# Layer-normed grouped-query attention with LoRA-merged output gate and residual

A Trainium2 kernel in raw Bass, and a series of changes to it. Each change is traced through the code, then its result is given.

The kernel walks 32 groups (4 batches times 8 key heads), each in four steps `j`, one per query head, and every engine runs its own `step(n, j)` program. Projections use seven Strassen-style products `P1` to `P7`, with each operand split into a high and a low part and three matmuls per pair of operand tiles, accumulating in two `proj_ps` banks. SP issues the loads and stores, PE does matmuls and transposes, ACT takes high parts and activations, and Pool and DVE form low parts, sums and results. The output projection is summed over 32 values of `v` per batch into `acc` (the kernel's last two `v` are taken straight from `proj_ps`), multiplied by a gate kept in `gate_dram`, and added to `xT` in the slots that `result_slots` names. Counted semaphores such as `w_ready`, `out_free`, `fin_in` and `gate_out` order all of this by hand.

## The inputs

The reference program's inputs, by name, type and shape:

~~~text
L0_attn_x: float32 [4, 512, 1024]
L0_attn_Wq: float32 [4096, 1024]
L0_attn_Wk: float32 [1024, 1024]
L0_attn_Wv: float32 [1024, 1024]
L0_attn_Wo: float32 [1024, 4096]
L0_attn_q_norm_w: float32 [128]
L0_attn_k_norm_w: float32 [128]
L0_ffn_lora_A: float32 [8, 16, 1024]
L0_ffn_lora_B: float32 [8, 1024, 16]
L0_ffn_W: float32 [1024, 1024]
L0_ffn_bias: float32 [1024]
L0_ffn_lora_weights: float32 [8]
~~~

## The kernel

This version passes the check below. Parts that the changes do not touch are left out, as marked.

~~~python
from contextlib import ExitStack
import concourse.bass as bass
from concourse import mybir
ALU = mybir.AluOpType
ACT = mybir.ActivationFunctionType
F32 = mybir.dt.float32
F32R = mybir.dt.float32r
P = 128
BATCH, S, D = 4, 512, 1024
H, HKV, HD = 32, 8, 128
G = H // HKV
NT = S // P
NK = D // P
TILE = 1024
PW = P * NT * (NT + 1) // 2
RMS_EPS, LN_EPS = 1e-6, 1e-5
LORA_SCALE = 2.0
MASKED = -1e38
NG = BATCH * HKV
NH = NG * G
NV = NH
HALF = 448
COL = {"q0": 0, "q1": 128, "k": 256, "gate": 384, "q2": 512, "q3": 640, "v": 768}
NP = 7
HW = 2 * NP
P1, P2, P6, P7, P4, P5, P3 = range(NP)
UNIT = [(P1, P2), (P6, P7), (P4,), (P5, P3)]
FRESH = (P1, P6, P4, P5)
CHAINED = {P2: P1, P7: P6, P3: P5}
FILLS = [P1, P2, P7, P4, P6, P5, P3]
FILL_AT = {P1: (0, 0), P2: (0, 512), P7: (2, 0), P4: (2, 512), P6: (2, 0), P5: (0, 0), P3: (0, 512)}
FILL_SUM = {P7: 1, P6: 2, P5: 3, P3: 4}
KEPT = [P1, P2, P3, P5, P7, P4, P6]
DIRECT = 2 * P3
ON_DVE = 2 * P7
P_AT = [P * i * (i + 1) // 2 for i in range(NT)]
PT_AT = [sum(S - P * m for m in range(k)) for k in range(NT)]
def x_fills(n, j):
    b, g = divmod(n, HKV)
    if b + 1 == BATCH:
        return []
    at = {(6, 3): range(0, 4), (7, 0): range(4, 10), (7, 1): range(10, 14)}
    return [("x", b + 1, f) for f in at.get((g, j), ())]
def ln_group(b):
    return 6 if b == 1 else 5
def unit_pieces(n, j):
    return [(n + 1, p, t) for p in UNIT[j] for t in range(2)] if n + 1 < NG else []
# ... lines 48 to 68 left out
TURNS = turn_order()
TR = {key: i for i, key in enumerate(TURNS)}
LO = {key: i for i, key in enumerate(k for k in TURNS if k[0] != "z")}
PROJS = proj_order()
PJ = {key: i for i, key in enumerate(PROJS)}
def u_count(n, p, t):
    return HW * n + 2 * p + t + 1
def u_dve_count(n, p, t):
    return 10 * n + 2 * (p - 2) + t + 1
def u_act_count(n, p, t):
    return 4 * n + 2 * p + t + 1
def build_layer(nc, x_tok, x_first, xT, wa, wo, wT, lora_a, lora_bt, lw, ffn_b, qw, kw, rel, slopes,
                ident, outT):
    with ExitStack() as ctx:
        def sb(name, shape, dt=F32):
            return ctx.enter_context(nc.sbuf_tensor(name, shape, dt))
        def ps(name):
            return ctx.enter_context(nc.psum_tensor(name, [P, 512], F32))
        def sem(name):
            return ctx.enter_context(nc.semaphore(name))
        weff = nc.dram_tensor("weff", [NK, P, TILE], F32).ap()
        wo_in = nc.dram_tensor("wo_in", [HKV * 4, P, TILE], F32).ap()
        wu = nc.dram_tensor("wu", [HKV * HW, P, 2 * HALF], F32).ap()
        gate_dram = nc.dram_tensor("gate_dram", [2 * NK, P, S], F32).ap()
# ... lines 93 to 130 left out
        prep_in, prep_bst = [sem("prep_in0"), sem("prep_in1")], [sem("prep_bst0"), sem("prep_bst1")]
        prep_tst = [sem("prep_tst0"), sem("prep_tst1")]
        w_in = [sem(f"w_in{i}") for i in range(4)]
        b_in = [sem("b_in0"), sem("b_in1")]
        gate_out = sem("gate_out")
        fin_in = [sem(f"fin_in{i}") for i in range(4)]
        fin_last = [sem(f"fin_last{i}") for i in range(4)]
        res_out = [sem(f"res_out{i}") for i in range(4)]
        u_done, w_half = sem("u_done"), sem("w_half")
        out_done, s_done, tr_done, pv_done, weff_done = (
            sem(n) for n in ("out_done", "s_done", "tr_done", "pv_done", "weff_done"))
        u_act, w_hi_done, wb_hi_done = sem("u_act"), sem("w_hi_done"), sem("wb_hi_done")
        exp_done, tr_hi, ot_hi, v_hi_done = (sem(n) for n in ("exp_done", "tr_hi", "ot_hi", "v_hi_done"))
        gate_cols = sem("gate_cols")
        sq_done, ln_done, r0_done = sem("sq_done"), sem("ln_done"), sem("r0_done")
        z_free, gate_exp, lora_hi = sem("z_free"), sem("gate_exp"), sem("lora_hi")
        ln_log, ln_r0 = sem("ln_log"), sem("ln_r0")
        w_ready, wb_ready, bias_ready, v_ready = (
            sem(n) for n in ("w_ready", "wb_ready", "bias_ready", "v_ready"))
        sum_ready, slope_ready, lora_ready, fin_done, base_done = (
            sem(n) for n in ("sum_ready", "slope_ready", "lora_ready", "fin_done", "base_done"))
        u_dve, scored, rs_ready, prob_ready, tr_free, ot_free, out_free = (
            sem(n) for n in ("u_dve", "scored", "rs_ready", "prob_ready", "tr_free", "ot_free", "out_free"))
        w_first = sem("w_first")
        newton, k_ready, q_ready = sem("newton"), sem("k_ready"), sem("q_ready")
        gate_step, gate_ready = sem("gate_step"), sem("gate_ready")
        qkw_step, qkw_ready, lora_scaled, weff_ready = (
            sem(n) for n in ("qkw_step", "qkw_ready", "lora_scaled", "weff_ready"))
        ln_stat, ln_newton, ln_ready, ln_var = (
            sem(n) for n in ("ln_stat", "ln_newton", "ln_ready", "ln_var"))
        fin_step, base_step = sem("fin_step"), sem("base_step")
        prep_t = [sem("prep_t0"), sem("prep_t1")]
        passed = sem("passed")
        CONSTS = 3
        def flat(t, f32=False):
            ap = t[:]
            if len(ap.shape) == 3:
# ... lines 168 to 175 left out
        def prep_tile(g, h, a, c):
            at = 2 * a + c
            return prep_place(g, h)[:, at * 896:at * 896 + 896].rearrange("p (k n) -> p k n", k=2)
        def wt_slot(half, k):
            if half == 1:
                return flat(xtok)[:, 512 * k:512 * k + 512]
# ... lines 182 to 184 left out
        lora_b_hi, lora_b_lo = wb_hi[:, 1, :], wb_lo[:, 1, :]
        def result_slots(b, c):
            if b + 1 == BATCH and c >= 4:
                if c == 7:
                    return e_buf[:], z_buf[:]
                place = flat(raw)[:, (c - 4) * 1024:(c - 4) * 1024 + 1024]
            else:
                place = xtok[:, c % 4, :]
            return place[:, 0:S], place[:, S:2 * S]
# ... lines 194 to 196 left out
        def need(eng, semaphore, value):
            if value > 0:
                eng.wait_ge(semaphore, value)
# ... lines 200 to 204 left out
        def _(sp):
# ... lines 206 to 223 left out
            def load_product(n, p):
                for h in range(2):
                    load_w(HW * n + 2 * p + h)
            def load_b(v):
                if not 0 <= v < NV:
                    return
                need(sp, out_done, 4 * v - 4)
                if v < 32:
                    sp.wait_ge(wo_copied, 16 * (v + 1))
                sp.dma_start(wb_lo[:, v % 2, :].bitcast(F32), wo_in[v % 32]).then_inc(b_in[v % 2], 16)
            def copy_b(v):
                if v < 32:
                    need(sp, wo_copied, 16 * v)
                    sp.dma_start(wo_in[v], wo[v]).then_inc(wo_copied, 16)
            def load_weights(g, h):
                for a in range(2):
                    for tile, src, at, width, c in ((2, 0, 0, 256, 0), (0, 0, 256, 128, 0),
                                                    (0, 128, 320, 128, 1), (4, 0, 64, 256, 1)):
                        rows = wa[g * 6 + tile + a].rearrange("p (k n) -> p k n", k=4)
                        sp.dma_start(prep_tile(g, h, a, c)[:, :, at:at + width],
                                     rows[:, 2 * h:2 * h + 2, src:src + width]
                                     ).then_inc(prep_in[h], 16)
            def load_gate_weights(g, h):
                for a in range(2):
                    rows = weff[g].rearrange("p (k n) -> p k n", k=NK)
                    k = 4 * a + 2 * h
                    sp.dma_start(prep_tile(g, h, a, 0)[:, :, 384:448], rows[:, k:k + 2, 0:64]
                                 ).then_inc(prep_in[h], 16)
                    sp.dma_start(prep_tile(g, h, a, 1)[:, :, 0:64], rows[:, k:k + 2, 64:128]
                                 ).then_inc(prep_in[h], 16)
            def store_halves(g, h):
                sp.wait_ge(prep_in[h], 192 * (g + 1) - 64)
                if g == 0:
                    sp.wait_ge(gate_cols, NK)
                place = prep_place(g, h)
                kept = wu[(g * 2 + h) * NP:(g * 2 + h) * NP + 3].rearrange("s p n -> p s n")
                sp.dma_start(kept[:, 0, :], place[:, 0:896]).then_inc(prep_bst[h], 16)
                sp.dma_start(kept[:, 1:3, :], place[:, 2 * 896:4 * 896].rearrange("p (s n) -> p s n", s=2)
                             ).then_inc(prep_bst[h], 16)
            def store_sums(g, h):
                sp.wait_ge(prep_t[h], 4 * (g + 1))
                place = prep_place(g, h)
                kept = wu[(g * 2 + h) * NP + 3:(g * 2 + h) * NP + 7].rearrange("s p n -> p s n")
                sp.dma_start(kept, place[:, 0:4 * 896].rearrange("p (s n) -> p s n", s=4)
                             ).then_inc(prep_tst[h], 16)
            def load_gate_rows(half):
                for k in range(NK):
                    sp.dma_start(wt_slot(half, k), wT[k][:, half * 512:half * 512 + 512]
                                 ).then_inc(wt_in[k], 16)
            def store_gate_rows(half):
                for k in range(NK):
                    sp.wait_ge(weff_ready, half * NK + k + 1)
                    sp.dma_start(weff.rearrange("c d (k o) -> d c k o", k=NK)[:, 4 * half:4 * half + 4, k, :],
                                 wt_slot(half, k).rearrange("p (c o) -> p c o", o=P)
                                 ).then_inc(weff_out[half], 16)
            def store_gate(n):
                b, g = divmod(n, HKV)
                sp.wait_ge(gate_ready, n + 1)
                sp.dma_start(gate_dram[b % 2 * NK + g], z_buf[:]).then_inc(gate_out, 16)
            def load_result(b, half):
                if half == 0 and b + 1 < BATCH:
                    sp.wait_ge(tr_done, TR["x", b + 1, 2 * NP - 1] + 1)
                sp.wait_ge(gate_out, 16 * (HKV * b + 4 * half + 4))
                for c in range(4 * half, 4 * half + 4):
                    x, gate = result_slots(b, c)
                    if b + 1 < BATCH or half == 0:
                        need(sp, res_out[c % 4], 16 * (2 * b + half))
                    landed = fin_last if b + 1 == BATCH and half == 1 else fin_in
                    sp.dma_start(x, xT[b * NK + c]).then_inc(landed[c % 4], 16)
                    sp.dma_start(gate, gate_dram[b % 2 * NK + c]).then_inc(landed[c % 4], 16)
            def store_result(b, half):
                for c in range(4 * half, 4 * half + 4):
                    sp.wait_ge(fin_done, b * NK + c + 1)
                    sp.dma_start(outT[b * NK + c], result_slots(b, c)[0]).then_inc(res_out[c % 4], 16)
            for t in range(NT):
                sp.dma_start(xtok[:, t, :], x_first[:, t, :]).then_inc(x0_in[t], 16)
            load_gate_rows(0)
            load_weights(0, 0)
            sp.wait_ge(lora_ready, 2)
            load_weights(0, 1)
            store_gate_rows(0)
            store_halves(0, 0)
            store_halves(0, 1)
            sp.wait_ge(tr_done, TR["x", 0, 2 * NP - 1] + 1)
            load_gate_rows(1)
            store_sums(0, 0)
            store_sums(0, 1)
            store_gate_rows(1)
            sp.wait_ge(weff_out[0], 16 * NK)
            sp.wait_ge(prep_tst[0], 16)
            sp.wait_ge(w_ready, 2 * P5 + 1 - ON_DVE)
            load_weights(1, 0)
            load_gate_weights(1, 0)
            sp.wait_ge(prep_tst[1], 16)
            sp.wait_ge(w_ready, 2 * P5 + 2 - ON_DVE)
            sp.dma_start(rel_sb[:], rel).then_inc(rel_in, 16)
            load_product(0, P3)
            store_halves(1, 0)
            copy_b(0)
            sp.wait_ge(weff_out[1], 16 * NK)
            load_weights(1, 1)
            load_gate_weights(1, 1)
            load_w(HW)
# ... lines 327 to 330 left out
            def load_x(b):
                if b == 1:
                    for h in range(2):
                        sp.wait_ge(prep_tst[h], 16 * HKV)
                else:
                    for i in range(4):
                        sp.wait_ge(res_out[i], 16 * 2 * (b - 1))
                sp.dma_start(xtok[:], x_tok[b - 1]).then_inc(x_in, 16)
            def step(n, j):
                b, g = divmod(n, HKV)
                new = n + 2 if n + 2 < HKV else None
                ending = b - 1 if g in (0, 1) and b > 0 else None
                load_b(4 * n + j - 1)
                copy_b(4 * n + j + 1)
                if j == 0:
                    if g == 1 and ending is not None:
                        store_result(ending, 1)
                    if n + 1 < HKV:
                        store_sums(n + 1, 1)
                    load_product(n + 1, P6)
                    load_product(n + 1, P7)
                    if new is not None:
                        sp.wait_ge(prep_tst[1], 16 * new)
                        load_weights(new, 0)
                        load_gate_weights(new, 0)
                    if n == 6:
                        load_x(1)
                if j == 1:
                    if new is not None:
                        store_halves(new, 0)
                    load_product(n + 1, P4)
                    if g == 0 and ending is not None:
                        store_result(ending, 0)
                    load_product(n + 1, P5)
                if j == 2:
                    if g == 0 and ending is not None:
                        load_result(ending, 1)
                    if new is not None:
                        store_sums(new, 0)
                    load_product(n + 1, P3)
                    if new is not None:
                        sp.wait_ge(prep_tst[0], 16 * (new + 1))
                        load_weights(new, 1)
                        load_gate_weights(new, 1)
                    if n + 1 == NG:
                        store_gate(n)
                        load_result(b, 0)
                        load_result(b, 1)
                if j == 3:
                    if new is not None:
                        store_halves(new, 1)
                    load_product(n + 2, P1)
                    load_product(n + 2, P2)
                    if n + 1 < NG:
                        store_gate(n)
                    if g == 3 and 0 < b < BATCH - 1:
                        load_x(b + 1)
                    if g == 7 and b + 1 < BATCH:
                        load_result(b, 0)
            for n in range(NG):
                for j in range(G):
                    step(n, j)
            load_b(NV - 1)
            store_result(BATCH - 1, 0)
            store_result(BATCH - 1, 1)
            for i in range(4):
                sp.wait_ge(res_out[i], 16 * 2 * BATCH)
            sp.wait_ge(gate_out, 16 * NG)
            for h in range(2):
                sp.wait_ge(weff_out[h], 16 * NK)
# ... lines 401 to 403 left out
        def _(pe):
            def three(out, hi_l, lo_l, hi_r, lo_r, first, last, onto=False):
                pe.matmul(out, hi_l, hi_r, start=first, stop=False, skip_group_check=onto)
                pe.matmul(out, hi_l, lo_r, start=False, stop=False, skip_group_check=onto)
                return pe.matmul(out, lo_l, hi_r, start=False, stop=last, skip_group_check=onto)
            def proj_bank(key):
                at = PJ[key]
                if at >= 2:
                    old = PROJS[at - 2]
                    if old[0] == "o" and old[1] >= NV - 2:
                        pe.wait_ge(fin_step, NK * (BATCH - 1) + 4 * (old[1] - NV + 2) + old[2] + 1)
                    elif old[0] == "o":
                        pe.wait_ge(out_free, 4 * old[1] + old[2] + 1)
                    elif old[2] == P1:
                        pe.wait_ge(u_act, u_act_count(old[1], P2, old[3]))
                    else:
                        ended = {P6: P7, P4: P4, P5: P3}[old[2]]
                        pe.wait_ge(u_dve, u_dve_count(old[1], ended, old[3]))
                return proj_ps[at % 2]
            def turn_bank(key):
                at = TR[key]
                if at >= 3:
                    old = TURNS[at - 3]
                    if old[0] == "z":
                        pe.wait_ge(z_free, old[1] + 1)
                    else:
                        pe.wait_ge(tr_free, LO[old] + 1)
                return tr_ps[at % 3]
            def piece(n, p, t):
                if p in FRESH:
                    bank = proj_bank(("u", n, p, t))
                else:
                    bank = proj_ps[PJ["u", n, CHAINED[p], t] % 2]
                    if p == P2:
                        pe.wait_ge(u_act, u_act_count(n, P1, t))
                    else:
                        pe.wait_ge(u_dve, u_dve_count(n, CHAINED[p], t))
                b, g = divmod(n, HKV)
                if g == 0 and t == 0:
                    pe.wait_ge(tr_free, LO["x", b, 2 * FILLS.index(p) + 1] + 1)
                tok = slice(t * P, t * P + P)
                for h in range(2):
                    w = HW * n + 2 * p + h
                    if t == 0 and w < ON_DVE:
                        pe.wait_ge(w_first, w + 1)
                    elif t == 0:
                        pe.wait_ge(w_ready, w + 1 - ON_DVE)
                    for i in range(2):
                        k = 2 * h + i
                        mm = three(bank[:, 0:HALF], xh[:, p, k, tok], xl[:, p, k, tok],
                                   wh[:, w % 4, i, :], wl[:, w % 4, i, :],
                                   p in FRESH and k == 0, k == 3, p in CHAINED)
                    if h == 0 and t == 1:
                        mm.then_inc(w_half, 1)
                mm.then_inc(u_done, 1)
            def turn_x(key):
                _, b, f = key
                p = FILLS[f // 2]
                row, col = FILL_AT[p]
                if p in FILL_SUM:
                    pe.wait_ge(sum_ready, 4 * b + FILL_SUM[p])
                else:
                    pe.wait_ge(ln_ready, 4 * b + (4 if p == P4 else 2))
                bank = turn_bank(key)
                for i in range(2):
                    for t in range(2):
                        c = col + (2 * (f % 2) + i) * P
                        mm = pe.transpose(bank[:, i * 256 + t * P:i * 256 + t * P + P],
                                          xtok[:, row + t, c:c + P], ident_sb[:])
                mm.then_inc(tr_done, 1)
            def turn_rows(key, col):
                bank = turn_bank(key)
                for t in range(NT):
                    mm = pe.transpose(bank[:, t * P:t * P + P], raw[:, t, col:col + P], ident_sb[:])
                mm.then_inc(tr_done, 1)
            def turn_keys(n):
                pe.wait_ge(k_ready, n + 1)
                turn_rows(("k", n), COL["k"])
# ... lines 482 to 487 left out
            def turn_probs(m, key_tiles):
                for k in key_tiles:
                    bank = turn_bank(("p", m, k))
                    for i in range(k, NT):
                        a = P_AT[i] + k * P
                        mm = pe.transpose(bank[:, i * P:i * P + P], prob[:, a:a + P], ident_sb[:])
                    mm.then_inc(tr_done, 1)
            def score_tile(m, i):
                j = m % 4
# ... lines 497 to 506 left out
            def attend(m, k):
# ... lines 508 to 511 left out
                           pT_hi[:, w], pT_lo[:, w], k == 0, k == NT - 1)
                if k == NT - 1:
                    mm.then_inc(pv_done, 1)
            def out_ready(v):
                pe.wait_ge(wb_ready, v + 1)
                pe.wait_ge(ot_free, v // 2 * 2 + 2)
            def out_proj(v, c):
                bank = proj_bank(("o", v, c))
                pair = v % 4 // 2
                for hh in range(2):
                    w = slice(hh * 512 + c * P, hh * 512 + c * P + P)
                    mm = three(bank[:], wb_hi[:, v % 2, w], wb_lo[:, v % 2, w],
                               o_hi[:, pair, hh, :], o_lo[:, pair, hh, :], hh == 0, hh == 1)
                mm.then_inc(out_done, 1)
            def merge_gate(half, k):
                n = half * NK + k
                need(pe, weff_ready, n - 2)
                a, o = slice(k * P, k * P + P), slice(half * 512, half * 512 + 512)
                three(merge_ps[n % 3][:], lora_a_hi[:, a], lora_a_lo[:, a], lora_b_hi[:, o],
                      lora_b_lo[:, o], True, True).then_inc(weff_done, 1)
            pe.wait_ge(ident_in, 16)
            for f in range(4):
                turn_x(("x", 0, f))
            pe.wait_ge(lora_ready, 2)
            for k in range(NK):
                merge_gate(0, k)
# ... lines 538 to 556 left out
            def step(n, j):
                m, v = 4 * n + j, 4 * n + j - 2
                pe.wait_ge(tr_free, LO["q", n, j] + 1)
                score_tile(m, 0)
                score_tile(m, 1)
                if m > 0:
                    attend_ready(m - 1)
                    attend(m - 1, 0)
                score_tile(m, 2)
                if m > 0:
                    attend(m - 1, 1)
                    attend(m - 1, 2)
                score_tile(m, 3)
                if m > 0:
                    attend(m - 1, 3)
                if j == 0:
                    turn_queries(n, 1)
                    turn_gate(n)
                if j == 1:
                    turn_queries(n, 2)
                    turn_queries(n, 3)
                if j == 3 and n + 1 < NG:
                    turn_keys(n + 1)
                    turn_queries(n + 1, 0)
                pieces, fills = unit_pieces(n, j), x_fills(n, j)
                for u in pieces:
                    piece(*u)
                    if fills:
                        turn_x(fills.pop(0))
                if v >= 0:
                    out_ready(v)
                    for c in range(2):
                        out_proj(v, c)
                        if fills:
                            turn_x(fills.pop(0))
                pe.wait_ge(prob_ready, m + 1)
                turn_probs(m, (0, 1, 2))
                if v >= 0:
                    out_proj(v, 2)
                turn_probs(m, (3,))
                if v >= 0:
                    out_proj(v, 3)
# ... lines 599 to 609 left out
        def _(act):
# ... lines 611 to 646 left out
            def take_piece(n, p, t):
                act.wait_ge(u_done, u_count(n, p, t))
                act.activation(raw[:, t + 2 if p == P1 else t, 0:HALF],
                               proj_ps[PJ["u", n, P1, t] % 2][:, 0:HALF], ACT.Copy).then_inc(u_act, 1)
            def squares(heads, row, turn):
                need(act, sq_done, turn - 1)
# ... lines 653 to 679 left out
            def keys_hi(n):
                take_hi(("k", n), kT_hi[:], scale=qkw[:, 0:1])
            def queries_hi(n, j):
                take_hi(("q", n, j), qT_hi[:, j % 2, :])
# ... lines 684 to 698 left out
            def head_out(m):
                act.wait_ge(pv_done, m + 1)
                act.activation(o_hi[:, m % 4 // 2, m % 2, :], ot_ps[:], ACT.Copy).then_inc(ot_hi, 1)
# ... lines 702 to 844 left out
        def _(pool):
# ... lines 846 to 852 left out
            def low_w(w):
# ... lines 854 to 856 left out
                pool.tensor_tensor(w_slot(wl, w), w_slot(wl, w, True), w_slot(wh, w), ALU.subtract
                                   ).then_inc(w_ready, 1)
            def low_product(n, p):
                for h in range(2):
                    low_w(HW * n + 2 * p + h)
            def low_b(v):
                if not 0 <= v < NV:
                    return
                pool.wait_ge(wb_hi_done, v + 1)
                pool.tensor_tensor(wb_lo[:, v % 2, :], wb_lo[:, v % 2, :].bitcast(F32), wb_hi[:, v % 2, :],
                                   ALU.subtract).then_inc(wb_ready, 1)
            def bias_of(m):
                if m >= NH:
# ... lines 870 to 872 left out
                pool.tensor_scalar(bias_sb[:, m % 2, :], rel_sb[:], slope[:, m % H:m % H + 1], None,
                                   ALU.mult).then_inc(bias_ready, 1)
            def values_lo(n):
                pool.wait_ge(v_hi_done, n + 1)
                pool.tensor_tensor(v_lo[:], raw[:, :, COL["v"]:COL["v"] + HD], v_hi[:], ALU.subtract
                                   ).then_inc(v_ready, 1)
            def x_sum(b, what):
                r11, r12 = xtok[:, 0:2, 0:512], xtok[:, 0:2, 512:1024]
                r21, r22 = xtok[:, 2:4, 0:512], xtok[:, 2:4, 512:1024]
                if what == P7:
                    pool.wait_ge(ln_ready, 4 * b + 4)
                    pool.tensor_tensor(r21, r11, r21, ALU.subtract).then_inc(sum_ready, 1)
                if what == P6:
                    pool.wait_ge(sum_ready, 4 * b + 1)
                    pool.wait_ge(tr_done, TR["x", b, 5] + 1)
                    pool.tensor_tensor(r21, r22, r21, ALU.subtract).then_inc(sum_ready, 1)
                if what == P5:
                    pool.wait_ge(sum_ready, 4 * b + 2)
                    pool.wait_ge(tr_done, TR["x", b, 1] + 1)
                    pool.tensor_tensor(r11, r21, r11, ALU.add).then_inc(sum_ready, 1)
                if what == P3:
                    pool.wait_ge(tr_done, TR["x", b, 3] + 1)
                    pool.tensor_tensor(r12, r12, r21, ALU.subtract).then_inc(sum_ready, 1)
            def weight_sums(g, h):
                b11, b12, b21, b22 = (prep_tile(g, h, a, c) for a in range(2) for c in range(2))
                c = 4 * g
                pool.wait_ge(prep_bst[h], 32 * (g + 1))
                pool.tensor_tensor(b11, b12, b11, ALU.subtract).then_inc(prep_t[h], 1)
                pool.tensor_tensor(b12, b22, b12, ALU.subtract).then_inc(prep_t[h], 1)
                pool.wait_ge(prep_t[h], c + 1)
                pool.tensor_tensor(b22, b22, b11, ALU.subtract).then_inc(prep_t[h], 1)
                pool.wait_ge(prep_t[h], c + 3)
                pool.tensor_tensor(b21, b21, b22, ALU.subtract).then_inc(prep_t[h], 1)
            pool.wait_ge(lora_hi, 1)
            pool.tensor_tensor(lora_a_lo, lora_a_raw, lora_a_hi, ALU.subtract).then_inc(lora_ready, 1)
            pool.wait_ge(lora_hi, 2)
            pool.tensor_tensor(lora_b_lo, lora_b_raw, lora_b_hi, ALU.subtract).then_inc(lora_ready, 1)
            pool.wait_ge(const_in, 16 * CONSTS)
            for i, (width, factor) in enumerate(((4, 2.0 ** -1), (8, 2.0 ** -2), (16, 2.0 ** -4))):
                need(pool, slope_ready, i)
                pool.tensor_scalar(slope[:, width:2 * width], slope[:, 0:width], factor, None, ALU.mult
                                   ).then_inc(slope_ready, 1)
            wait_alone(pool, slope_ready, 3)
            for p in (P7, P6, P5, P3):
                x_sum(0, p)
# ... lines 918 to 925 left out
            def step(n, j):
                b, g = divmod(n, HKV)
                m, v = 4 * n + j, 4 * n + j - 2
                next_x = b + 1 if b + 1 < BATCH else None
                bias_of(m + 1)
                low_b(v + 1)
                if (g, j) == (6, 3) and next_x is not None and b > 0:
                    x_sum(next_x, P7)
                if (g, j) == (7, 0) and next_x is not None:
                    x_sum(next_x, P6)
                if j == 0:
                    values_lo(n)
                if (g, j) == (7, 0) and next_x is not None:
                    x_sum(next_x, P5)
                if (g, j) == (7, 1) and next_x is not None:
                    x_sum(next_x, P3)
                if j in (1, 3) and n + 2 < HKV:
                    weight_sums(n + 2, j // 2)
                if g == 0 and b > 0 and j in (1, 3):
                    finish(b - 1, j // 2)
                low_product(*[(n + 1, P6), (n + 1, P4), (n + 1, P3), (n + 2, P1)][j])
                if (g, j) == (6, 3) and b == 0:
                    x_sum(1, P7)
                if j == 3 and n + 1 == NG:
                    for c in range(4):
                        add_base(c)
                if j != 2:
                    low_product(*[(n + 1, P7), (n + 1, P5), None, (n + 2, P2)][j])
            def add_base(c):
                x = result_slots(BATCH - 1, c)[0]
                pool.wait_ge(base_step, c + 1)
                pool.tensor_tensor(x, x, acc[:, c, :], ALU.add).then_inc(base_done, 1)
            def finish(b, half):
                for c in range(4 * half, 4 * half + 4):
                    x, gate = result_slots(b, c)
                    if b + 1 == BATCH:
                        pool.wait_ge(base_done, c + 1)
                    pool.wait_ge(fin_step, b * NK + c + 1)
                    pool.tensor_tensor(x, x, gate, ALU.add).then_inc(fin_done, 1)
            for n in range(NG):
                for j in range(G):
                    step(n, j)
            low_b(NV - 1)
            for c in range(4, NK):
                add_base(c)
            for half in range(2):
                finish(BATCH - 1, half)
        @block.vector
        def _(dve):
            def newton_step(b):
                r, t, x = rinv_x[:], tmp_x[:], var_x[:]
                dve.tensor_tensor(t, r, r, ALU.mult).then_inc(ln_newton, 1)
                dve.wait_ge(ln_newton, 5 * b + 1)
                dve.tensor_tensor(t, t, x, ALU.mult).then_inc(ln_newton, 1)
                dve.wait_ge(ln_newton, 5 * b + 2)
                dve.tensor_scalar(t, t, -0.5, 1.5, ALU.mult, ALU.add).then_inc(ln_newton, 1)
                dve.wait_ge(ln_newton, 5 * b + 3)
                dve.tensor_tensor(r, r, t, ALU.mult).then_inc(ln_newton, 1)
                dve.wait_ge(ln_newton, 5 * b + 4)
                dve.scalar_tensor_tensor(out=shift_x[:], in0=mv[:, :, 0], scalar=-1.0, in1=r, op0=ALU.mult,
                                         op1=ALU.mult).then_inc(ln_newton, 1)
            def ln_stats(b, tiles):
                if b > 0 and 0 in tiles:
# ... lines 989 to 1001 left out
                dve.wait_ge(ln_stat, 2 * b + 2)
                dve.tensor_scalar(var_x[:], mv[:, :, 1], LN_EPS, None, ALU.add).then_inc(ln_var, 1)
            def ln_factors(b):
                dve.wait_ge(ln_r0, b + 1)
                newton_step(b)
            def row_factors(n, part):
# ... lines 1008 to 1010 left out
                r, t, x = rinv[:, at], tmp[:, at], ss[:, at]
                dve.tensor_tensor(t, r, r, ALU.mult).then_inc(newton, 1)
                dve.wait_ge(newton, 3 * chain + 1)
                dve.scalar_tensor_tensor(out=t, in0=x, scalar=HD * RMS_EPS, in1=t, op0=ALU.add,
                                         op1=ALU.mult).then_inc(newton, 1)
                dve.wait_ge(newton, 3 * chain + 2)
                dve.scalar_tensor_tensor(out=t, in0=t, scalar=3.0, in1=r, op0=ALU.subtract,
                                         op1=ALU.mult).then_inc(newton, 1)
                dve.wait_ge(newton, 3 * chain + 3)
            def scale_rows(head):
# ... lines 1021 to 1026 left out
            def take_lo(key, dst, hi, src=None, scale=None):
# ... lines 1028 to 1030 left out
                if scale is None:
                    dve.tensor_tensor(dst, bank, hi, ALU.subtract).then_inc(tr_free, 1)
                else:
                    dve.scalar_tensor_tensor(out=dst, in0=bank, scalar=scale, in1=hi, op0=ALU.mult,
# ... lines 1035 to 1039 left out
            def keys_lo(n):
                take_lo(("k", n), kT_lo[:], kT_hi[:], scale=qkw[:, 0:1])
# ... lines 1042 to 1046 left out
            def take_piece(n, p, t):
# ... lines 1048 to 1055 left out
                dve.wait_ge(u_done, u_count(n, p, t))
                dve.tensor_tensor(dst, src, bank, ALU.add).then_inc(u_dve, 1)
            def score_max(m, i):
                w = P * (i + 1)
                wait_alone(dve, s_done, 4 * m + i + 1)
                dve.tensor_tensor_reduce(prob[:, P_AT[i]:P_AT[i] + w], sc_ps[i % 2][:, 0:w],
                                         bias_sb[:, m % 2, S - w:S], -1.0, 3e38,
                                         ALU.add, ALU.min, negmax[:, i:i + 1]).then_inc(scored, 1)
            def row_sums_inverse(m):
                dve.wait_ge(exp_done, 4 * m + 4)
                dve.reciprocal(rs_inv[:], rowsum[:]).then_inc(rs_ready, 1)
            def head_out(m):
                o = (slice(None), m % 4 // 2, m % 2, slice(None))
                dve.wait_ge(ot_hi, m + 1)
                dve.tensor_tensor(o_lo[o], ot_ps[:], o_hi[o], ALU.subtract).then_inc(ot_free, 1)
            def add_out(v, c):
                if not 0 <= v:
                    return
                bank = proj_ps[PJ["o", v, c] % 2][:]
                a = acc[:, v % 2 * 4 + c, :]
                dve.wait_ge(out_done, 4 * v + c + 1)
                if (v, c) == (0, 0):
                    dve.wait_ge(prep_tst[0], 32)
                if v % 32 < 2:
                    dve.tensor_copy(a, bank).then_inc(out_free, 1)
                else:
                    dve.tensor_tensor(a, a, bank, ALU.add).then_inc(out_free, 1)
            def gate_sum(n):
                dve.wait_ge(gate_exp, n + 1)
                dve.tensor_scalar(e_buf[:], e_buf[:], 1.0, None, ALU.add).then_inc(gate_step, 1)
            def gate_inverse(n, quarter):
                e = e_buf[:, quarter * P:(quarter + 1) * P]
# ... lines 1088 to 1092 left out
            def gate_product(n):
                dve.wait_ge(gate_step, 2 * n + 2)
                dve.tensor_tensor(z_buf[:], z_buf[:], e_buf[:], ALU.mult).then_inc(gate_ready, 1)
            def result(b, c):
                gate = result_slots(b, c)[1]
                dve.wait_ge(out_free, 4 * (32 * b + 30 + c // 4) + c % 4 + 1)
                dve.wait_ge(fin_in[c % 4], 32 * (2 * b + c // 4 + 1))
                dve.tensor_tensor(gate, gate, acc[:, c, :], ALU.mult).then_inc(fin_step, 1)
            def base(c):
                dve.wait_ge(out_free, 4 * (NV - 4 + c // 4) + c % 4 + 1)
                if c < 4:
                    dve.wait_ge(fin_in[c], 32 * (2 * (BATCH - 1) + 1))
                else:
                    dve.wait_ge(fin_last[c % 4], 32)
                dve.tensor_tensor(acc[:, c, :], acc[:, c, :], result_slots(BATCH - 1, c)[1], ALU.mult
                                  ).then_inc(base_step, 1)
            def last_result(c):
                v, gate = NV - 2 + c // 4, result_slots(BATCH - 1, c)[1]
                bank = proj_ps[PJ["o", v, c % 4] % 2][:]
                dve.wait_ge(base_step, c + 1)
                dve.wait_ge(out_done, 4 * v + c % 4 + 1)
                dve.tensor_tensor(gate, gate, bank, ALU.mult).then_inc(fin_step, 1)
            def weight_sum(g, h, p):
                b11, b12, b21, b22 = (prep_tile(g, h, a, c) for a in range(2) for c in range(2))
                if p == P5:
                    dve.wait_ge(prep_bst[h], 32 * (g + 1))
                    dve.tensor_tensor(b11, b12, b11, ALU.subtract).then_inc(prep_t[h], 1)
                if p == P7:
                    dve.tensor_tensor(b12, b22, b12, ALU.subtract).then_inc(prep_t[h], 1)
                if p == P6:
                    dve.wait_ge(prep_t[h], 4 * g + 1)
                    dve.tensor_tensor(b22, b22, b11, ALU.subtract).then_inc(prep_t[h], 1)
                if p == P4:
                    dve.wait_ge(prep_t[h], 4 * g + 3)
                    dve.tensor_tensor(b21, b21, b22, ALU.subtract).then_inc(prep_t[h], 1)
            def weight_sums(g, h):
                for p in (P5, P7, P6, P4):
                    weight_sum(g, h, p)
            def low_first(p):
                a, c = {P1: (0, 0), P2: (1, 0), P6: (1, 1)}[p]
                for h in range(2):
                    w = 2 * p + h
                    dve.wait_ge(w_hi_done, w + 1)
                    dve.tensor_tensor(wl[:, w % 4], prep_tile(0, h, a, c), wh[:, w % 4], ALU.subtract
                                      ).then_inc(w_first, 1)
            def merge_gate(half, k):
                n = half * NK + k
                dve.wait_ge(wt_in[k], 16 * (half + 1))
                dve.wait_ge(weff_done, n + 1)
                w = wt_slot(half, k)
                dve.tensor_tensor(w, w, merge_ps[n % 3][:], ALU.add).then_inc(weff_ready, 1)
            dve.memset(eps_sb[:], HD * RMS_EPS)
            ln_stats(0, range(NT))
# ... lines 1146 to 1150 left out
            dve.wait_ge(const_in, 16 * CONSTS)
            dve.tensor_tensor(qkw[:], qw_sb[:], kw_sb[:], ALU.mult).then_inc(qkw_step, 1)
            dve.wait_ge(qkw_step, 1)
            dve.tensor_scalar(qkw[:], qkw[:], float(HD) ** 0.5, None, ALU.mult).then_inc(qkw_ready, 1)
            for f in range(4):
                x_lo(("x", 0, f))
# ... lines 1157 to 1191 left out
            def step(n, j):
# ... lines 1193 to 1217 left out
                    row_factors(n, 1)
                    scale_rows("q2")
                    scale_rows("q3")
                    if n == 0:
                        weight_sums(1, 1)
                late_gate = g == 7 and next_x
                if j == 3 and not more:
                    for c in range(4):
                        base(c)
                pieces, fills = unit_pieces(n, j), x_fills(n, j)
                turned = []
                for i, u in enumerate(pieces):
                    p, t = u[1:]
                    if p not in (P1, P2):
                        take_piece(*u)
# ... lines 1233 to 1273 left out
                probs_lo(m, 3)
                add_out(v, 3)
            for n in range(NG):
                for j in range(G):
                    step(n, j)
            head_out(NH - 1)
            for c in range(4, NK):
                base(c)
            for c in range(NK):
                last_result(c)
def kernel(**inputs):
    import numpy as np
    import concourse.bacc as bacc
    from concourse.bass_utils import run_bass_kernel_spmd
    def f(name):
        return np.asarray(inputs[name])
# ... lines 1290 to 1299 left out
    arrays = {
# ... lines 1301 to 1313 left out
        "slopes": np.tile(np.array([start * start ** i for i in range(G)], np.float32), (P, 1)),
# ... lines 1315 to 1318 left out
    args = [nc.dram_tensor(k, v.shape, F32, kind="ExternalInput").ap() for k, v in arrays.items()]
    outT = nc.dram_tensor("outT", (BATCH * NK, P, S), F32, kind="ExternalOutput").ap()
# ... lines 1321 to 1324 left out
~~~

## The check

Each version is built for the chip and then run in the instruction-level simulator with its race detector on. The run must end, and the outputs must be finite and agree with the reference within bounds. A version can fail by a data race (a PSUM bank conflict among them), a semaphore race, a deadlock, NaN or inf, wrong values, a read of memory that it has not written, or a refusal by the build. The simulator fills memory that was never written with NaN and refuses most reads of bytes that still belong to an earlier tile.

## Change 1, to the kernel above

~~~diff
--- before.py
+++ after.py
@@ -288,9 +288,8 @@
                     x, gate = result_slots(b, c)
                     if b + 1 < BATCH or half == 0:
                         need(sp, res_out[c % 4], 16 * (2 * b + half))
-                    landed = fin_last if b + 1 == BATCH and half == 1 else fin_in
-                    sp.dma_start(x, xT[b * NK + c]).then_inc(landed[c % 4], 16)
-                    sp.dma_start(gate, gate_dram[b % 2 * NK + c]).then_inc(landed[c % 4], 16)
+                    sp.dma_start(x, xT[b * NK + c]).then_inc(fin_in[c % 4], 16)
+                    sp.dma_start(gate, gate_dram[b % 2 * NK + c]).then_inc(fin_in[c % 4], 16)
             def store_result(b, half):
                 for c in range(4 * half, 4 * half + 4):
                     sp.wait_ge(fin_done, b * NK + c + 1)
~~~

The change makes `load_result` increment `fin_in` for every half of every batch, where the second half of the last batch used to increment `fin_last`. Two things are to be checked: whether a `fin_in[c]` count that `base` waits for shows that the first half has landed, and whether every wait on `fin_last` in `base` still has increments that reach it.

`load_result` issues two DMAs per column, so each half adds 32 to `fin_in[c % 4]`. Batches 0 to 2 bring each of the four to 192, the first half of batch 3 to 224, and its second half now to 256. `base` waits for `32 * (2 * (BATCH - 1) + 1)`, which is 224. Both calls for batch 3 stand together in step (31, 2). For the second half, `if b + 1 < BATCH or half == 0:` skips the `res_out` wait, and its `gate_out` wait for 512 is met by `store_gate(31)`, issued before either half. SP therefore does not wait for the first half to land. Up to 16 engines add their increments separately, so part of the 224 can come from the second half while bytes of the first are still in flight.

The removed line chose `fin_last`; both DMAs now name `fin_in`, so `dve.wait_ge(fin_last[c % 4], 32)` would park DVE. Those calls follow the loop, while `base(0)` runs inside its last step, so the ambiguous 224 is met first.

Verdict: it fails with a semaphore race.

Result: the version failed with a semaphore race.

~~~text
SemaphoreRace: DVE (I-34560) waits for semaphore $136 fin_in0 >= 224, which can be met by SP (I-1912) (incremented it to 208), SP (I-1913) (incremented it to 224) and also by SP (I-1924) (incremented it to 240), SP (I-1925) (incremented it to 256): on hardware the wait may pass after either.
~~~

## Change 2, to the kernel above

~~~diff
--- before.py
+++ after.py
@@ -315,8 +315,8 @@
             load_weights(1, 0)
             load_gate_weights(1, 0)
             sp.wait_ge(prep_tst[1], 16)
-            sp.wait_ge(w_ready, 2 * P5 + 2 - ON_DVE)
             sp.dma_start(rel_sb[:], rel).then_inc(rel_in, 16)
+            store_gate_rows(1)
             load_product(0, P3)
             store_halves(1, 0)
             copy_b(0)
@@ -373,9 +373,7 @@
                         load_weights(new, 1)
                         load_gate_weights(new, 1)
                     if n + 1 == NG:
-                        store_gate(n)
                         load_result(b, 0)
-                        load_result(b, 1)
                 if j == 3:
                     if new is not None:
                         store_halves(new, 1)
~~~

The change replaces a `w_ready` wait by a `store_gate_rows(1)` call after the `rel_sb` load, and drops `store_gate(n)` and `load_result(b, 1)` from the last group. Two things are to be checked: whether the reads behind the removed `w_ready` wait end before later loads overwrite their bytes, and whether `gate_out` and `fin_last` still reach every count waited for.

The removed line asked for 2 * 5 + 2 - 6 = 6 increments of `w_ready`; the line asking for 5 stays. That place narrows by one Pool subtraction. What decides is the line added beside it.

`gate_out` loses its last store: 31 stores give 496, while SP ends on `sp.wait_ge(gate_out, 16 * NG)`, 512. `fin_last` loses its only call, so `base(4)` waits for 32 that never come. Both stalls lie at the end of the kernel.

The third place is in the prologue. `store_gate_rows(1)` still stands after `store_sums(0, 1)`, so it now runs twice. The second call waits for `weff_ready` 9 to 16, already reached, and writes the same eight slices of `weff`. SP waits between the calls on `weff_out[0]`, `prep_tst` and `w_ready`, never on `weff_out[1]`. The Trainium skill's "DMA: Bandwidth & Descriptors" says that DMAs on one queue may finish writes out of order. The bytes are equal, but no wait orders the second call's writes after the first's, and this is met first.

Verdict: it fails with a data race.

Result: the version failed with a data race.

~~~text
RaceCondition: Single-core race (core 0)
WRITE(weff) without proper synchronization with prior op WRITE(weff) that updates weff_out1 to 16, but this WRITE only waited on weff_out1 >= 0. Both are SDMA packets (numbered per (queue, engine) ring, over the whole run, in the order their producers registered them): prior is packets on HWDGE queue of SP (qSPDynamicHW) engines 0,1,2,3,4,5,6,7,8,9,10,11,12,13,14,15 (#50 on engine 0); current is packets on HWDGE queue of SP (qSPDynamicHW) engines 0,1,2,3,4,5,6,7,8,9,10,11,12,13,14,15 (#71 on engine 0): same ring (engine 0), but no packet from #50 up to (not including) #71 carries DMB or WB, an [cut]
[cut]
~~~

## Change 3, to the kernel above

This one passes the check and is taken as given; a later change starts from it.

~~~diff
--- before.py
+++ after.py
@@ -134,7 +134,6 @@
         b_in = [sem("b_in0"), sem("b_in1")]
         gate_out = sem("gate_out")
         fin_in = [sem(f"fin_in{i}") for i in range(4)]
-        fin_last = [sem(f"fin_last{i}") for i in range(4)]
         res_out = [sem(f"res_out{i}") for i in range(4)]
         u_done, w_half = sem("u_done"), sem("w_half")
         out_done, s_done, tr_done, pv_done, weff_done = (
@@ -288,9 +287,8 @@
                     x, gate = result_slots(b, c)
                     if b + 1 < BATCH or half == 0:
                         need(sp, res_out[c % 4], 16 * (2 * b + half))
-                    landed = fin_last if b + 1 == BATCH and half == 1 else fin_in
-                    sp.dma_start(x, xT[b * NK + c]).then_inc(landed[c % 4], 16)
-                    sp.dma_start(gate, gate_dram[b % 2 * NK + c]).then_inc(landed[c % 4], 16)
+                    sp.dma_start(x, xT[b * NK + c]).then_inc(fin_in[c % 4], 16)
+                    sp.dma_start(gate, gate_dram[b % 2 * NK + c]).then_inc(fin_in[c % 4], 16)
             def store_result(b, half):
                 for c in range(4 * half, 4 * half + 4):
                     sp.wait_ge(fin_done, b * NK + c + 1)
@@ -373,16 +371,13 @@
                         load_weights(new, 1)
                         load_gate_weights(new, 1)
                     if n + 1 == NG:
-                        store_gate(n)
                         load_result(b, 0)
-                        load_result(b, 1)
                 if j == 3:
                     if new is not None:
                         store_halves(new, 1)
                     load_product(n + 2, P1)
                     load_product(n + 2, P2)
-                    if n + 1 < NG:
-                        store_gate(n)
+                    store_gate(n)
                     if g == 3 and 0 < b < BATCH - 1:
                         load_x(b + 1)
                     if g == 7 and b + 1 < BATCH:
@@ -391,6 +386,7 @@
                 for j in range(G):
                     step(n, j)
             load_b(NV - 1)
+            load_result(BATCH - 1, 1)
             store_result(BATCH - 1, 0)
             store_result(BATCH - 1, 1)
             for i in range(4):
@@ -410,9 +406,7 @@
                 at = PJ[key]
                 if at >= 2:
                     old = PROJS[at - 2]
-                    if old[0] == "o" and old[1] >= NV - 2:
-                        pe.wait_ge(fin_step, NK * (BATCH - 1) + 4 * (old[1] - NV + 2) + old[2] + 1)
-                    elif old[0] == "o":
+                    if old[0] == "o":
                         pe.wait_ge(out_free, 4 * old[1] + old[2] + 1)
                     elif old[2] == P1:
                         pe.wait_ge(u_act, u_act_count(old[1], P2, old[3]))
@@ -946,28 +940,17 @@
                 low_product(*[(n + 1, P6), (n + 1, P4), (n + 1, P3), (n + 2, P1)][j])
                 if (g, j) == (6, 3) and b == 0:
                     x_sum(1, P7)
-                if j == 3 and n + 1 == NG:
-                    for c in range(4):
-                        add_base(c)
                 if j != 2:
                     low_product(*[(n + 1, P7), (n + 1, P5), None, (n + 2, P2)][j])
-            def add_base(c):
-                x = result_slots(BATCH - 1, c)[0]
-                pool.wait_ge(base_step, c + 1)
-                pool.tensor_tensor(x, x, acc[:, c, :], ALU.add).then_inc(base_done, 1)
             def finish(b, half):
                 for c in range(4 * half, 4 * half + 4):
                     x, gate = result_slots(b, c)
-                    if b + 1 == BATCH:
-                        pool.wait_ge(base_done, c + 1)
                     pool.wait_ge(fin_step, b * NK + c + 1)
                     pool.tensor_tensor(x, x, gate, ALU.add).then_inc(fin_done, 1)
             for n in range(NG):
                 for j in range(G):
                     step(n, j)
             low_b(NV - 1)
-            for c in range(4, NK):
-                add_base(c)
             for half in range(2):
                 finish(BATCH - 1, half)
         @block.vector
@@ -1098,20 +1081,6 @@
                 dve.wait_ge(out_free, 4 * (32 * b + 30 + c // 4) + c % 4 + 1)
                 dve.wait_ge(fin_in[c % 4], 32 * (2 * b + c // 4 + 1))
                 dve.tensor_tensor(gate, gate, acc[:, c, :], ALU.mult).then_inc(fin_step, 1)
-            def base(c):
-                dve.wait_ge(out_free, 4 * (NV - 4 + c // 4) + c % 4 + 1)
-                if c < 4:
-                    dve.wait_ge(fin_in[c], 32 * (2 * (BATCH - 1) + 1))
-                else:
-                    dve.wait_ge(fin_last[c % 4], 32)
-                dve.tensor_tensor(acc[:, c, :], acc[:, c, :], result_slots(BATCH - 1, c)[1], ALU.mult
-                                  ).then_inc(base_step, 1)
-            def last_result(c):
-                v, gate = NV - 2 + c // 4, result_slots(BATCH - 1, c)[1]
-                bank = proj_ps[PJ["o", v, c % 4] % 2][:]
-                dve.wait_ge(base_step, c + 1)
-                dve.wait_ge(out_done, 4 * v + c % 4 + 1)
-                dve.tensor_tensor(gate, gate, bank, ALU.mult).then_inc(fin_step, 1)
             def weight_sum(g, h, p):
                 b11, b12, b21, b22 = (prep_tile(g, h, a, c) for a in range(2) for c in range(2))
                 if p == P5:
@@ -1221,9 +1190,6 @@
                     if n == 0:
                         weight_sums(1, 1)
                 late_gate = g == 7 and next_x
-                if j == 3 and not more:
-                    for c in range(4):
-                        base(c)
                 pieces, fills = unit_pieces(n, j), x_fills(n, j)
                 turned = []
                 for i, u in enumerate(pieces):
@@ -1277,10 +1243,10 @@
                 for j in range(G):
                     step(n, j)
             head_out(NH - 1)
-            for c in range(4, NK):
-                base(c)
-            for c in range(NK):
-                last_result(c)
+            for half in range(2):
+                for c in range(4):
+                    add_out(NV - 2 + half, c)
+                    result(BATCH - 1, 4 * half + c)
 def kernel(**inputs):
     import numpy as np
     import concourse.bacc as bacc
~~~

## Change 4, on top of change 3

This one passes the check and is taken as given; some later changes start from it.

~~~diff
--- before.py
+++ after.py
@@ -146,8 +146,8 @@
         ln_log, ln_r0 = sem("ln_log"), sem("ln_r0")
         w_ready, wb_ready, bias_ready, v_ready = (
             sem(n) for n in ("w_ready", "wb_ready", "bias_ready", "v_ready"))
-        sum_ready, slope_ready, lora_ready, fin_done, base_done = (
-            sem(n) for n in ("sum_ready", "slope_ready", "lora_ready", "fin_done", "base_done"))
+        sum_ready, slope_ready, lora_ready, fin_done = (
+            sem(n) for n in ("sum_ready", "slope_ready", "lora_ready", "fin_done"))
         u_dve, scored, rs_ready, prob_ready, tr_free, ot_free, out_free = (
             sem(n) for n in ("u_dve", "scored", "rs_ready", "prob_ready", "tr_free", "ot_free", "out_free"))
         w_first = sem("w_first")
@@ -157,7 +157,7 @@
             sem(n) for n in ("qkw_step", "qkw_ready", "lora_scaled", "weff_ready"))
         ln_stat, ln_newton, ln_ready, ln_var = (
             sem(n) for n in ("ln_stat", "ln_newton", "ln_ready", "ln_var"))
-        fin_step, base_step = sem("fin_step"), sem("base_step")
+        fin_step = sem("fin_step")
         prep_t = [sem("prep_t0"), sem("prep_t1")]
         passed = sem("passed")
         CONSTS = 3
@@ -306,15 +306,14 @@
             load_gate_rows(1)
             store_sums(0, 0)
             store_sums(0, 1)
-            store_gate_rows(1)
             sp.wait_ge(weff_out[0], 16 * NK)
             sp.wait_ge(prep_tst[0], 16)
             sp.wait_ge(w_ready, 2 * P5 + 1 - ON_DVE)
             load_weights(1, 0)
             load_gate_weights(1, 0)
             sp.wait_ge(prep_tst[1], 16)
-            sp.wait_ge(w_ready, 2 * P5 + 2 - ON_DVE)
             sp.dma_start(rel_sb[:], rel).then_inc(rel_in, 16)
+            store_gate_rows(1)
             load_product(0, P3)
             store_halves(1, 0)
             copy_b(0)
~~~

## Change 5, on top of change 4

~~~diff
--- before.py
+++ after.py
@@ -308,7 +308,6 @@
             store_sums(0, 1)
             sp.wait_ge(weff_out[0], 16 * NK)
             sp.wait_ge(prep_tst[0], 16)
-            sp.wait_ge(w_ready, 2 * P5 + 1 - ON_DVE)
             load_weights(1, 0)
             load_gate_weights(1, 0)
             sp.wait_ge(prep_tst[1], 16)
~~~

The change removes the `w_ready` wait that stood between the `prep_tst[0]` wait and `load_weights(1, 0)`. Two things are to be checked: whether every read of group 0's weights through `prep_place(0, 0)` ends before `load_weights(1, 0)` writes, and whether the remaining waits order the reads of `prep_place(0, 1)` before `rel_sb` is written.

`add_out` holds its first write of `acc` until `prep_tst[0]` is 32, the stores of half 0 for groups 0 and 1, so both sets of weights stand in `acc` and `load_weights(1, 0)` overwrites group 0's. `DIRECT` is 12: below it group 0's products are split from the weights in place, half 0 from `prep_place(0, 0)`, on DVE in `low_first` for `w` 0 to 5 and on Pool in its own `low_first` for `w` 6 to 11. Pool's `low_first` increments `w_ready`, so the removed count, 2 * 5 + 1 - 6 = 5, stood for `w` 6 to 10, with 6, 8 and 10 the half-0 products of `P7`, `P4` and `P5`.

The wait left directly ahead, `prep_tst[0]` at 16, says that the DMA of `store_sums(0, 0)` has ended, and `weff_out[0]` counts gate rows. Neither counts a subtraction of Pool's `low_first`. The load can therefore write `b12`, where `P7`'s sum stands, while Pool's `low_first` still reads it for `w` 6, and the low part would mix in group 1's weights.

At the second place `prep_tst[1]` still precedes `rel_sb`, but SP reaches that line only after this load, so the unordered write to `acc` is met first.

Verdict: it fails with a data race.

Result: the version failed with a data race.

~~~text
RaceCondition: Single-core race (core 0)
WRITE(acc) without proper synchronization with prior op READ(acc) which is Pool instruction #15, but this WRITE is only synchronized with Pool instructions through #14. The current op is SDMA packets on HWDGE queue of SP (qSPDynamicHW) engines 0,1,2,3,4,5,6,7,8,9,10,11,12,13,14,15 (#52 on engine 0).
Prior Instruction I-26330 :  PL TensorTensor wait:S[w_hi_done]>=7 out=[dt.float32r@wl_set+1792:[[3584, 128], [1, 896]]] in=[dt.float32@acc_set+896:[[4096, 128], [1, 896]], dt.float32r@wh_set+1792:[[3584, 128], [1, 896]]] op=AluOpType.subtract  update:S[w_ready]++1
[cut]
~~~

## Change 6, on top of change 4

~~~diff
--- before.py
+++ after.py
@@ -306,14 +306,15 @@
             load_gate_rows(1)
             store_sums(0, 0)
             store_sums(0, 1)
+            store_gate_rows(1)
             sp.wait_ge(weff_out[0], 16 * NK)
             sp.wait_ge(prep_tst[0], 16)
             sp.wait_ge(w_ready, 2 * P5 + 1 - ON_DVE)
             load_weights(1, 0)
             load_gate_weights(1, 0)
             sp.wait_ge(prep_tst[1], 16)
+            sp.wait_ge(w_ready, 2 * P5 + 2 - ON_DVE)
             sp.dma_start(rel_sb[:], rel).then_inc(rel_in, 16)
-            store_gate_rows(1)
             load_product(0, P3)
             store_halves(1, 0)
             copy_b(0)
@@ -370,13 +371,16 @@
                         load_weights(new, 1)
                         load_gate_weights(new, 1)
                     if n + 1 == NG:
+                        store_gate(n)
                         load_result(b, 0)
+                        load_result(b, 1)
                 if j == 3:
                     if new is not None:
                         store_halves(new, 1)
                     load_product(n + 2, P1)
                     load_product(n + 2, P2)
-                    store_gate(n)
+                    if n + 1 < NG:
+                        store_gate(n)
                     if g == 3 and 0 < b < BATCH - 1:
                         load_x(b + 1)
                     if g == 7 and b + 1 < BATCH:
~~~

The change moves `store_gate_rows(1)` forward, restores a `w_ready` wait, and in the last group issues `store_gate(n)` and `load_result(b, 1)` at `j == 2`, keeping the load after the loop. Two things are to be checked: whether `fin_in` counts show `result` which half has landed, and whether the load after the loop writes its slots only when `result` and `finish` are not using them.

At `j == 2` of group 31 SP now issues `store_gate(31)`, `load_result(3, 0)` and `load_result(3, 1)`; the version it starts from also calls `load_result(BATCH - 1, 1)` after the loop, and that call stays. Each `fin_in` therefore goes 192, 224, 256 and then 288. `result(3, 4)` waits for `32 * (2 * 3 + 1 + 1)`, which is 256. The first load of the second half already reaches that, so the count does not cover the repeated load.

The repeated load writes the slots of `c` 4 to 7. For `c` 4, `result_slots` gives the first 1024 elements of `raw`, with the gate in elements 512 to 1023. Ahead of it SP waits for `gate_out` at 512, long met, and `if b + 1 < BATCH or half == 0:` skips the `res_out` wait. No line there waits for `fin_step` or `fin_done`. Meanwhile DVE runs `dve.tensor_tensor(gate, gate, acc[:, c, :], ALU.mult)` in place. The second DMA may write the gate under that read, or replace the product with the plain gate before `finish` adds it. Read and write of `raw` are unordered.

Verdict: it fails with a data race.

Result: the version failed with a data race.

~~~text
RaceCondition: Single-core race (core 0)
READ(raw) without proper synchronization with prior op WRITE(raw) that updates fin_in0 to 288, but this READ only waited on fin_in0 >= 256. The prior op is SDMA packets on HWDGE queue of SP (qSPDynamicHW) engines 0,1,2,3,4,5,6,7,8,9,10,11,12,13,14,15 (#989 on engine 0).
Prior Instruction I-1938 :  SP DMACopy out=[dt.float32@raw_set+512:[[3584, 128], [1, 512]]] in=[dt.float32@gate_dram_set+786432:[[512, 128], [1, 512]]] queue=qSPDynamicHW mode=Copy oob_is_err=True cce_op=AluOpType.bypass single_packet=False ant_dge_precooked=True  update:S[fin_in0]+=16
[cut]
~~~

## Change 7, to the kernel above

~~~diff
--- before.py
+++ after.py
@@ -515,14 +515,25 @@
             def out_ready(v):
                 pe.wait_ge(wb_ready, v + 1)
                 pe.wait_ge(ot_free, v // 2 * 2 + 2)
+            def out_head(v, c, hh, bank):
+                pair = v % 4 // 2
+                w = slice(hh * 512 + c * P, hh * 512 + c * P + P)
+                return three(bank[:], wb_hi[:, v % 2, w], wb_lo[:, v % 2, w],
+                             o_hi[:, pair, hh, :], o_lo[:, pair, hh, :], hh == 0, hh == 1)
             def out_proj(v, c):
                 bank = proj_bank(("o", v, c))
-                pair = v % 4 // 2
-                for hh in range(2):
-                    w = slice(hh * 512 + c * P, hh * 512 + c * P + P)
-                    mm = three(bank[:], wb_hi[:, v % 2, w], wb_lo[:, v % 2, w],
-                               o_hi[:, pair, hh, :], o_lo[:, pair, hh, :], hh == 0, hh == 1)
-                mm.then_inc(out_done, 1)
+                out_head(v, c, 0, bank)
+                out_head(v, c, 1, bank).then_inc(out_done, 1)
+            def out_first(v):
+                pe.wait_ge(wb_ready, v + 1)
+                pe.wait_ge(ot_free, v // 2 * 2 + 1)
+                banks = []
+                for c in range(2):
+                    banks.append(proj_bank(("o", v, c)))
+                    out_head(v, c, 0, banks[c])
+                pe.wait_ge(ot_free, v // 2 * 2 + 2)
+                for c in range(2):
+                    out_head(v, c, 1, banks[c]).then_inc(out_done, 1)
             def merge_gate(half, k):
                 n = half * NK + k
                 need(pe, weff_ready, n - 2)
@@ -583,7 +594,9 @@
                     piece(*u)
                     if fills:
                         turn_x(fills.pop(0))
-                if v >= 0:
+                if n + 1 == NG and v % 2 == 0:
+                    out_first(v)
+                elif v >= 0:
                     out_ready(v)
                     for c in range(2):
                         out_proj(v, c)
~~~

The change splits `out_proj` by head and, for even `v` in the last group, runs the first head's matmuls of two columns before waiting for the second head. Two things are to be checked: whether `ot_free` at `v // 2 * 2 + 1` means that `o_hi` and `o_lo` of the first head are complete, and whether both `proj_ps` banks keep their partial sums across the second wait.

`out_first` runs at `n` 31 for `v` 122 and 124. Head `m` is stored at `o_hi[:, m % 4 // 2, m % 2, :]`, so `hh` 0 of an even `v` is head `v`. ACT writes `o_hi` and increments `ot_hi`; DVE's `head_out(m)` waits for `m + 1` of it, writes `o_lo` and increments `ot_free`, once per head in order. The wait for `v // 2 * 2 + 1`, which is `v + 1`, thus follows both writes of head `v`. The second wait, `v + 2`, needs head `v + 1`, whose `attend(m - 1, 3)` PE has already issued earlier in the step.

Columns 0 and 1 take adjacent places in the projection order, so `at % 2` gives different banks. The Trainium skill's "PSUM — Partial Sum Buffer" limits what `start=True` clears to its own 2 KiB bank, so column 1 leaves column 0's sum intact. Head 1 passes `first` as false and accumulates. Between the two heads PE issues only a wait, and DVE reads a bank only after `out_done`, which head 1's last matmul increments. Both sums survive.

Verdict: it passes the check.

Result: the version passed the check.
